# A change to a kernel

A Trainium2 kernel in raw Bass for eight cores. Each change is traced through the code before it is run; then its result is given, and at the end why.

## The inputs

The reference program's inputs, by name, type and shape, before any split over the cores:

~~~text
x: float32 [4, 512, 512]
ctx_1024: float32 [4, 512, 256]
g_xattn: float32 [2]
g_ffn: float32 [2]
L0_xattn_Wq: float32 [128, 256]
L0_xattn_bq: float32 [128]
L0_xattn_Wk: float32 [128, 256]
L0_xattn_bk: float32 [128]
L0_ffn_w_gate_up: float32 [4096, 512]
L0_ffn_w_down: float32 [512, 2048]
L1_xattn_Wq: float32 [512, 2048]
L1_xattn_Wk: float32 [256, 2048]
L1_xattn_Wv: float32 [256, 2048]
L1_xattn_Wo: float32 [2048, 512]
L1_xattn_gq: float32 [128]
L1_xattn_gk: float32 [128]
L1_ffn_gate_w: float32 [512, 8]
L1_ffn_w1: float32 [8, 512, 256]
L1_ffn_b1: float32 [8, 256]
L1_ffn_w2: float32 [8, 256, 512]
L1_ffn_b2: float32 [8, 512]
L1_ffn_shared_w1: float32 [512, 512]
L1_ffn_shared_b1: float32 [512]
L1_ffn_shared_w2: float32 [512, 512]
L1_ffn_shared_b2: float32 [512]
~~~

## The kernel

This version passes the check below. Parts that the changes do not touch are left out, as marked.

~~~python
from contextlib import ExitStack
import numpy as np
from concourse import mybir
F32 = mybir.dt.float32
F32R = mybir.dt.float32r
ALU = mybir.AluOpType
ACT = mybir.ActivationFunctionType
AX_X = mybir.AxisListType.X
CORES = 8
P = 128
B, S, D = 4, 512, 512
N = B * S // CORES
HALVES = S // N
T = N // P
SC = S // P
DC = D // P
CC = 256 // P
# ... lines 18 to 21 left out
H, HD = 16, 128
PAIRS = H // 2
QUADS = H // 4
E = 8
EXPERT_GROUPS = E + 2
EPS = 1e-5
TILE = 1024
COL_BQ, COL_BK, COL_GQ, COL_GK, COL_B1 = 4, 5, 6, 7, 8
NCOL = COL_B1 + EXPERT_GROUPS * IC
RAW_SLOTS, RING = 3, 4
WARM_UP, KEEP_WARM = 7, (6, 5)
# ... lines 33 to 42 stand in the diff
for _g in range(SWIGLU_GROUPS + 1):
    for _block in ([("g", _g), ("u", _g)] if _g < SWIGLU_GROUPS else []) + ([("d", _g - 1)] if _g else []):
        SWIGLU_ORDER += [_block] + SWIGLU_FILL.get(_block, [])
EVAC_ORDER = []
for _x in SWIGLU_ORDER:
    EVAC_ORDER.append(_x)
    if _x[0] in "gud" or (_x[0] == "K" and _x[2] == 3):
        EVAC_ORDER.append(("split", _x[:2]))
for _n in range(len(EVAC_ORDER) - 1, -1, -1):
    if EVAC_ORDER[_n][0] == "split":
        _m = _n + 1
# ... lines 54 to 65 stand in the diff
OUT_LAST = [(12, 1), (13, 1), (15, 0), (14, 1), (15, 1)]
OUT_ORDER = [x for h in range(1, H) for x in OUT_FIRST[h]] + OUT_LAST
QUERY_LEAD = 3
FIRST_RELEASES = {h: [("Wq", h // 2 + 1)] for h in range(1, 12, 2)}
SECOND_RELEASES = {h: [("Wo", h // 2 - 1)] for h in range(3, 10, 2)}
FIRST_RELEASES[14] = [("Wo", 4), ("Wq", 7)]
SECOND_RELEASES[15] = [("Wo", 5)]
ATTENTION_TILES = [("Wq", 1)] + [x for p in range(2, PAIRS) for x in (("Wq", p), ("Wo", p - 2))] + [
    ("Wo", PAIRS - 2), ("Wo", PAIRS - 1)]
EXPERT_TILES = [("w1", 0)] + [x for g in range(1, EXPERT_GROUPS) for x in (("w1", g), ("w2", g - 1))] + [
# ... lines 76 to 82 stand in the diff
    return LO_ON_VECTOR[:i + 1].count(LO_ON_VECTOR[i])
def wo_count(h, t):
    return OUT_ORDER.index((h, t)) + 1
def kv_at(task):
    return KV_TASKS.index(task)
def kv_done(n):
    return KV_BANK[:n + 1].count(KV_BANK[n])
def kv_count(kind, task):
    return [x[0] for x in KV_TASKS[:kv_at(task) + 1]].count(kind)
def three(nc, out, a_hi, a_lo, b_hi, b_lo, first, last):
    nc.tensor.matmul(out, a_hi, b_hi, start=first, stop=False)
    nc.tensor.matmul(out, a_hi, b_lo, start=False, stop=False)
    return nc.tensor.matmul(out, a_lo, b_hi, start=False, stop=last)
def expert_parts(g):
    return LAST_PARTS if g == EXPERT_GROUPS - 1 else [(t, slice(0, D)) for t in range(T)]
def f32(ap):
    return ap.bitcast(F32)
def build(nc, x_in, ctx_in, wa_in, wkv_in, wb_in, wc_in, wd_in, cols_in, gate_in, b2_in, out):
    ctx = ExitStack()
    with ctx:
        def sb(name, shape, dt=F32):
            return ctx.enter_context(nc.sbuf_tensor(name, shape, dt))
        def sem(name):
            return ctx.enter_context(nc.semaphore(name))
        X = sb("X", [P, T, D])
        XN = sb("XN", [P, T, D])
        P32 = XN
        RAW = sb("RAW", [P, RAW_SLOTS, TILE])
        SQ = sb("SQ", [P, 512])
        IDENT = sb("IDENT", [P, P])
        COLS = sb("COLS", [P, NCOL])
# ... lines 114 to 116 left out
        TG = sb("TG", [P, 4])
        GQK = sb("GQK", [P, 1])
        ONE = sb("ONE", [P, 2])
        WARM = sb("WARM", [P, 2])
# ... lines 121 to 126 left out
        SUMS = sb("SUMS", [P, SC])
        RSUM = sb("RSUM", [P, SC])
        NB = sb("NB", [P, T])
        SSK = sb("SSK", [P, SC, 4])
        RK = sb("RK", [P, SC, 4])
        VQ = sb("VQ", [P, 2 * T])
        SQ_Q = sb("SQ_Q", [P, 2 * HD])
        RQ = sb("RQ", [P, 2, 2, T])
        XTh = sb("XTh", [P, DC, N], F32R)
        XTl = sb("XTl", [P, DC, N], F32R)
# ... lines 137 to 140 left out
        KT = sb("KT", [P, H * 2 * S], F32R)
        V012 = sb("V012", [P, 3, 2, SC, 512], F32R)
        with nc.sbuf_tensor("WORK", [P, 4096], F32) as WORK:
            pass
        V3 = sb("V3", [P, 2, SC, 512], F32R)
        PS = ctx.enter_context(nc.psum_tensor("PS", [P, 8, 512], F32))
        CTh, CTl = (CP[:, k, :].rearrange("p (c n) -> p c n", c=CC) for k in range(2))
        PTh, PTl = (CP[:, k, :].rearrange("p (c n) -> p c n", c=SC) for k in range(2))
        K32 = WORK[:, 2048:4096].rearrange("p (t n) -> p t n", t=SC)
        def keys(h):
            return KT[:, 2 * S * h:2 * S * h + S], KT[:, 2 * S * h + S:2 * S * (h + 1)]
        def values(q):
            v = V012[:, q] if q < 3 else V3
            return v[:, 0], v[:, 1]
        warm = sem("warm")
        setup, cols_ld, x_ld, tanh_done, gqk_done = (sem(n) for n in ("setup", "cols_ld", "x_ld", "tanh_done", "gqk_done"))
        raw_ld = [sem(f"raw_ld{k}") for k in range(RAW_SLOTS)]
        w_hi, w_lo = sem("w_hi"), [sem("w_lo_pool"), sem("w_lo_vector")]
        ctx_ld = [sem(f"ctx_ld{c}") for c in range(CC)]
        ctx_hi, ctx_lo, wa_hi, wa_lo = (sem(n) for n in ("ctx_hi", "ctx_lo", "wa_hi", "wa_lo"))
# ... lines 161 to 168 stand in the diff
        g_mm, u_mm, silu, h32, h_hi, h_lo, d_mm, b_acc = (
            sem("b_" + n) for n in ("g_mm", "u_mm", "silu", "h32", "h_hi", "h_lo", "d_mm", "acc"))
        q_mm, q_cp, q_sq, qt_mm, q_hi, q_lo, vq, rq, s_mm, c_max, c_nb, c_exp, c_rsum, c_nrm, c_t_mm, c_t_hi, c_t_lo = (
            sem("c_" + n) for n in ("q_mm", "q_cp", "q_sq", "qt_mm", "q_hi", "q_lo", "vq", "rq", "s_mm", "max", "nb", "exp", "rsum", "nrm",
                                    "t_mm", "t_hi", "t_lo"))
        pv_mm, o_hi, o_lo, wo_mm, c_acc = (sem("c_" + n) for n in ("pv_mm", "o_hi", "o_lo", "wo_mm", "acc"))
        gate_ld, gate_hi, gate_lo, b2_hi, b2_lo, tri = (sem("d_" + n) for n in ("gate_ld", "gate_hi", "gate_lo", "b2_hi", "b2_lo", "tri"))
        lgt_mm, lgt, lg_mm, lg, gate_exp, gate_step, gates, gt_mm, gt_hi, gt_lo = (
            sem("d_" + n) for n in ("lgt_mm", "lgt", "lg_mm", "lg", "gate_exp", "gate_step", "gates", "gt_mm", "gt_hi", "gt_lo"))
        e1_mm, e32, e_hi, e_lo, e2_mm, d_acc, stored = (
            sem("d_" + n) for n in ("e1_mm", "e32", "e_hi", "e_lo", "e2_mm", "acc", "stored"))
        def tile_source(tile):
            kind, k = tile
            if kind in ("K", "V"):
# ... lines 183 to 199 left out
        def wait_tile(pe, tile):
            i = TILE_AT[tile]
            pe.wait_ge(w_lo[LO_ON_VECTOR[i]], lo_count(i))
        def tile_hi(act, i):
            slot, loads = raw_of(i)
            act.wait_ge(raw_ld[slot], 16 * loads)
            if i >= RING:
                act.wait_ge(*tile_done(TILES[i - RING]))
            nc.scalar.activation(W_hi[:, i % RING, :], RAW[:, slot, :], ACT.Copy).then_inc(w_hi, 1)
        def tile_lo(eng, ops, i):
            eng.wait_ge(w_hi, i + 1)
            ops.tensor_tensor(W_lo[:, i % RING, :], RAW[:, raw_of(i)[0], :], f32(W_hi[:, i % RING, :]),
                              ALU.subtract).then_inc(w_lo[LO_ON_VECTOR[i]], 1)
        def lo_after(eng, ops, tile):
            i = TILE_AT[tile] + RING
            if i < len(TILES) and LO_ON_VECTOR[i] == (ops is nc.vector):
                tile_lo(eng, ops, i)
        def tile_after(act, tile):
# ... lines 218 to 224 stand in the diff
            nc.vector.bn_aggr(MV[:, t, :], ST[:, t, :]).then_inc(ln_mv, 1)
        def ln_rsqrt(pool, k):
            for t in range(T):
                pool.wait_ge(ln_mv, T * k + t + 1)
                nc.gpsimd.tensor_scalar(VE[:, t:t + 1], MV[:, t, 1:2], EPS, None, ALU.add).then_inc(ln_ve, 1)
                pool.wait_ge(ln_ve, T * k + t + 1)
                nc.gpsimd.tensor_tensor(RSTD[:, t:t + 1], VE[:, t:t + 1], NHALF[:, 0:1], ALU.pow).then_inc(ln_rstd, 1)
        def ln_scale(dve, k, t):
            dve.wait_ge(ln_rstd, T * k + t + 1)
            nc.vector.tensor_scalar(XN[:, t, :], X[:, t, :], MV[:, t, 0:1], RSTD[:, t:t + 1], ALU.subtract,
                                    ALU.mult).then_inc(ln_xn, 1)
        def ln_transpose(pe, k, t):
            pe.wait_ge(ln_xn, T * k + t + 1)
            for c in range(DC):
                last = nc.tensor.transpose(PS[:, LN_BANKS[k][t], c * P:(c + 1) * P], XN[:, t, c * P:(c + 1) * P], IDENT[:, :])
            last.then_inc(ln_tr, 1)
        def ln_tile(k, t):
            rows = slice(t * P, (t + 1) * P)
            return PS[:, LN_BANKS[k][t], :].rearrange("p (c n) -> p c n", c=DC), XTh[:, :, rows], XTl[:, :, rows]
        def ln_hi_part(act, k, t):
            bank, hi, _ = ln_tile(k, t)
            act.wait_ge(ln_tr, T * k + t + 1)
            nc.scalar.activation(hi, bank, ACT.Copy).then_inc(ln_hi, 1)
        def ln_lo_part(dve, k, t):
            bank, hi, lo = ln_tile(k, t)
            dve.wait_ge(ln_hi, T * k + t + 1)
            nc.vector.tensor_tensor(lo, bank, f32(hi), ALU.subtract).then_inc(ln_lo, 1)
        def kv_tensor(pe, task):
# ... lines 253 to 260 stand in the diff
                for c in range(SC):
                    pe.wait_ge(k_norm, SC * q + c + 1)
                    last = nc.tensor.transpose(PS[:, bank, c * P:(c + 1) * P], K32[:, c, t * HD:(t + 1) * HD], IDENT[:, :])
            else:
                wait_tile(pe, (kind, q))
                wh, wl = parts((kind, q))
                for c in range(CC):
                    rows = slice(t * P, (t + 1) * P)
                    last = three(nc, PS[:, bank, :], CTh[:, c, rows], CTl[:, c, rows], wh[:, c * 512:(c + 1) * 512],
                                 wl[:, c * 512:(c + 1) * 512], c == 0, c == CC - 1)
            last.then_inc(kv_mm, 1)
        def kv_scalar(act, task):
            kind, q, t = task
            n = kv_at(task)
# ... lines 275 to 281 stand in the diff
                nc.scalar.activation(values(q)[0][:, t, :], bank, ACT.Copy).then_inc(v_hi, 1)
        def kv_vector(dve, task):
            kind, q, t = task
# ... lines 285 to 300 stand in the diff
                nc.vector.scalar_tensor_tensor(kl, bank, GQK[:, 0:1], f32(kh), ALU.mult, ALU.subtract).then_inc(
                    kv_free[KV_BANK[n]], 1)
            else:
                vh, vl = values(q)
                dve.wait_ge(v_hi, kv_count("V", task))
# ... lines 306 to 312 stand in the diff
            pool.wait_ge(k_rms, n)
            k = K32[:, t, :].rearrange("p (h d) -> p h d", h=4)
            nc.gpsimd.tensor_tensor(k, k, RK[:, t, :].unsqueeze(2).to_broadcast([P, 4, HD]), ALU.mult).then_inc(k_norm, 1)
        AP32 = WORK[:, 0:2048].rearrange("p (t n) -> p t n", t=SC)
        APTh = KT[:, 8192:10240].rearrange("p (c m) -> p c m", c=SC)
        APTl = KT[:, 10240:12288].rearrange("p (c m) -> p c m", c=SC)
        QKh = KT[:, 12288:13312].rearrange("p (j n) -> p j n", j=2)
        QKl = KT[:, 13312:14336].rearrange("p (j n) -> p j n", j=2)
        WAh = KT[:, 14336:14848].rearrange("p (c n) -> p c n", c=CC)
        WAl = KT[:, 14848:15360].rearrange("p (c n) -> p c n", c=CC)
# ... lines 323 to 325 left out
        def head_parts(h):
            at = 2 * S * h
            return KT[:, at:at + N], KT[:, at + N:at + 2 * N]
# ... lines 329 to 336 left out
        BIAS = [COLS[:, COL_BQ:COL_BQ + 1], COLS[:, COL_BK:COL_BK + 1]]
        A_QK_BANK = [2, 3]
        GATE_BANK, UP_BANK = [6, 4], [7, 5]
        Q_BANK, O_BANK, S_BANK, T_BANK = 2, 3, 4, 6
        LG_BANK, GT_BANK, E1_BANK, E2_BANK = 0, 1, [2, 3], [4, 6]
        Q32 = SQ
        LOG = SQ[:, 0:16].rearrange("p (t e) -> p t e", t=T)
        RANK = SQ[:, 16:32].rearrange("p (t e) -> p t e", t=T)
        GATES = SQ[:, 32:50].rearrange("p (t e) -> p t e", t=T)
        GS = SQ[:, 50:66].rearrange("p (t e) -> p t e", t=T)
        LGT = XN[0:E, 1, 0:N]
        LMAX, GSUM = SQ[:, 66:68], SQ[:, 68:70]
        CMP, CEQ = (SQ[:, 192 + 128 * k:320 + 128 * k].rearrange("p (t e j) -> p t e j", t=T, e=E) for k in range(2))
# ... lines 350 to 362 stand in the diff
                    if i >= RAW_SLOTS:
                        sp.wait_ge(w_lo[LO_ON_VECTOR[i - RAW_SLOTS]], lo_count(i - RAW_SLOTS))
                    sp.dma_start(RAW[:, raw_of(i)[0], :], tile_source(tile)).then_inc(raw_ld[raw_of(i)[0]], 16)
                    if tile == ("Wq", 0):
                        sp.dma_start(GATE_RAW[:, :, :], gate_in).then_inc(gate_ld, 16)
                        sp.dma_start(B2_RAW[:, :], b2_in).then_inc(gate_ld, 16)
                for n, (t, part) in enumerate(LAST_PARTS):
                    sp.wait_ge(d_acc, T * (EXPERT_GROUPS - 1) + n + 1)
                    sp.dma_start(out[t * P:(t + 1) * P, part], X[:, t, part]).then_inc(stored, 16)
                sp.wait_ge(stored, 16 * len(LAST_PARTS))
            @block.gpsimd
            def _(pool):
# ... lines 375 to 378 left out
                nc.gpsimd.memset(ONE[:, :], 1.0).then_inc(setup, 1)
# ... lines 380 to 385 left out
                def tile_after(tile):
                    lo_after(pool, nc.gpsimd, tile)
                def query_rms(p):
                    pool.wait_ge(q_sq, T * (p + 1))
                    nc.gpsimd.tensor_scalar(VQ[:, :], VQ[:, :], HD * EPS, None, ALU.add).then_inc(vq, 1)
                    pool.wait_ge(vq, p + 1)
                    if p >= 2:
# ... lines 393 to 408 stand in the diff
                    elif kind == "split":
                        if which[0] == ("d", SWIGLU_GROUPS - 2):
                            ln_rsqrt(pool, 2)
                        tile_after(which[0])
                tile_after(("V", 2))
                query_rms(0)
                tile_after(("Wq", 0))
                tile_after(("V", 3))
                for h in range(H):
                    if h % 2 and h + 1 < H:
                        query_rms((h + 1) // 2)
                    for tile in FIRST_RELEASES.get(h, []) + SECOND_RELEASES.get(h, []):
                        tile_after(tile)
                ln_rsqrt(pool, 3)
                tile_after(("Wo", PAIRS - 2))
                tile_after(("Wo", PAIRS - 1))
                for tile in EXPERT_TILES:
# ... lines 426 to 468 stand in the diff
                        act.wait_ge(d_mm, T * g)
                    nc.scalar.activation(QH[:, 0, :], H32, ACT.Copy).then_inc(h_hi, 1)
                for block_ in EVAC_ORDER:
                    kind, g = block_[:2]
                    if kind == "split":
                        tile_after(act, g)
                    elif kind == "g":
# ... lines 476 to 478 left out
                        nc.scalar.activation(SIL, PS[:, GATE_BANK[g % 2], :], ACT.Silu).then_inc(silu, 1)
# ... lines 480 to 487 left out
                def copy_queries(p, t):
# ... lines 489 to 492 left out
                    nc.scalar.activation(Q32[:, pair], PS[:, Q_BANK, pair], ACT.Copy).then_inc(q_cp, 1)
                def split_queries(p):
# ... lines 495 to 497 left out
                    nc.scalar.activation(QH[:, 0, :], PS[:, Q_BANK, :], ACT.Copy).then_inc(q_hi, 1)
                def exps(h, t):
# ... lines 500 to 502 left out
                    nc.scalar.activation(P32[:, t, :], PS[:, S_BANK + t, :], ACT.Exp, bias=NB[:, t:t + 1],
                                         scale=RQ[:, h // 2 % 2, h % 2, t:t + 1],
                                         accum_out=SUMS[:, t:t + 1]).then_inc(c_exp, 1)
                def head_hi(h):
                    act.wait_ge(pv_mm, h + 1)
                    nc.scalar.activation(head_parts(h)[0], PS[:, O_BANK, 0:N], ACT.Copy).then_inc(o_hi, 1)
# ... lines 509 to 513 left out
                tile_after(act, ("V", 2))
# ... lines 515 to 521 left out
                tile_after(act, ("Wq", 0))
# ... lines 523 to 526 left out
                tile_after(act, ("V", 3))
                for h in range(H):
# ... lines 529 to 551 left out
                    if h == 8:
# ... lines 553 to 555 left out
                        nc.scalar.activation(B2h, B2_RAW[:, :], ACT.Copy).then_inc(b2_hi, 1)
                head_hi(H - 1)
                act.wait_ge(warm, 2)
                nc.scalar.activation(WARM[:, 0:1], ONE[:, 0:1], ACT.Gelu).then_inc(warm, 1)
                tile_after(act, ("Wo", PAIRS - 2))
                def expert_hi(g):
# ... lines 562 to 564 left out
                    nc.scalar.activation(EH[g % 2][0].rearrange("p i n -> p (i n)"), E32[g % 2], ACT.Copy).then_inc(e_hi, 1)
# ... lines 566 to 569 left out
                nc.scalar.activation(LGT, PS[0:E, GT_BANK, 0:N], ACT.Copy).then_inc(lgt, 1)
                for g in range(EXPERT_GROUPS):
                    if g >= 2:
                        act.wait_ge(e_lo, g - 1)
                    for i in range(IC):
# ... lines 575 to 578 left out
                        nc.scalar.activation(E32[g % 2][:, i * N:(i + 1) * N], PS[:, E1_BANK[g % 2], i * N:(i + 1) * N], ACT.Gelu,
                                             bias=COLS[:, b1:b1 + 1]).then_inc(e32, 1)
# ... lines 581 to 585 left out
                    if g == 3:
                        act.wait_ge(gt_mm, 1)
                        nc.scalar.activation(GTh, PS[0:E + 1, GT_BANK, 0:N], ACT.Copy).then_inc(gt_hi, 1)
                    if g:
                        tile_after(act, ("w2", g - 1))
            @block.vector
            def _(dve):
                dve.wait_ge(raw_ld[1], 16)
                nc.vector.tensor_copy(WAh.rearrange("p c n -> p (c n)"), RAW[:, 1, 0:512]).then_inc(wa_hi, 1)
                dve.wait_ge(wa_hi, 1)
                nc.vector.tensor_tensor(WAl.rearrange("p c n -> p (c n)"), RAW[:, 1, 0:512],
                                        f32(WAh.rearrange("p c n -> p (c n)")), ALU.subtract).then_inc(wa_lo, 1)
                for c in range(CC):
# ... lines 599 to 608 stand in the diff
                for j in range(2):
# ... lines 610 to 658 stand in the diff
                late_keys = [("KT", QUADS - 1, j) for j in (2, 3)]
                for block_ in EVAC_ORDER:
                    kind, g = block_[:2]
                    if block_ in late_keys:
                        continue
                    if kind == "split":
                        lo_after(dve, nc.vector, g)
                    elif kind == "u":
# ... lines 667 to 670 left out
                        nc.vector.tensor_tensor(H32, SIL, PS[:, UP_BANK[g % 2], :], ALU.mult).then_inc(h32, 1)
# ... lines 672 to 691 left out
                def query_sums(p, t):
# ... lines 693 to 698 left out
                    for j in range(2):
                        q = Q32[:, (2 * t + j) * HD:(2 * t + j + 1) * HD]
                        last = nc.vector.scalar_tensor_tensor(SQ_Q[:, j * HD:(j + 1) * HD], q, 1.0, q, ALU.mult, ALU.mult,
                                                              accum_out=VQ[:, j * T + t:j * T + t + 1])
# ... lines 703 to 793 left out
                def gate_weights():
                    dve.wait_ge(gate_exp, 1)
                    rows = [P, T, E]
# ... lines 797 to 807 left out
                def add_expert(g):
                    for n, (t, part) in enumerate(expert_parts(g)):
# ... lines 810 to 812 left out
                        gate = TG[:, 3:4] if g in (0, EXPERT_GROUPS - 1) else GS[:, t, g - 1:g]
                        nc.vector.scalar_tensor_tensor(X[:, t, part], PS[:, expert_bank(g, n), part], gate, X[:, t, part],
                                                       ALU.mult, ALU.add).then_inc(d_acc, 1)
# ... lines 816 to 830 left out
            def _(pe):
                def keep_warm(products, bank):
                    for _ in range(products):
                        nc.tensor.matmul(PS[:, bank, 0:P], IDENT[:, :], IDENT[:, :], start=True, stop=True)
                pe.wait_ge(setup, 4)
                keep_warm(WARM_UP, 0)
                for c in range(CC):
                    for sem_, value, w, rows in ((ctx_hi, c + 1, WAh, CTh), (wa_lo, 1, WAl, CTh), (ctx_lo, c + 1, WAh, CTl)):
                        pe.wait_ge(sem_, value)
                        if c == 0:
                            pe.wait_ge(wa_hi, 1)
                        for j in range(2):
                            last = nc.tensor.matmul(PS[:, A_QK_BANK[j], :], w[:, c, j * P:(j + 1) * P], rows[:, c, :],
# ... lines 844 to 882 stand in the diff
                    kind, g = block_[:2]
                    if kind in ("K", "KT"):
                        kv_tensor(pe, block_)
                        continue
                    wait_tile(pe, block_)
                    wh, wl = parts(block_)
                    if kind == "d":
                        pe.wait_ge(h_lo, g + 1)
                        for t in range(T):
                            rows = slice(t * P, (t + 1) * P)
                            for i in range(IC):
                                last = three(nc, PS[:, t, :], Hh[:, i, rows], Hl[:, i, rows], wh[:, i * D:(i + 1) * D],
                                             wl[:, i * D:(i + 1) * D], g == 0 and i == 0, g == SWIGLU_GROUPS - 1 and i == IC - 1)
                            last.then_inc(d_mm, 1)
# ... lines 897 to 899 left out
                    bank = (GATE_BANK if kind == "g" else UP_BANK)[g % 2]
                    for i in range(IC):
                        for c in range(DC):
                            w = slice(c * GCOLS + i * P, c * GCOLS + (i + 1) * P)
                            last = three(nc, PS[:, bank, i * N:(i + 1) * N], wh[:, w], wl[:, w], XTh[:, c, :], XTl[:, c, :],
                                         c == 0, c == DC - 1)
                    last.then_inc(g_mm if kind == "g" else u_mm, 1)
                def queries(p, t):
# ... lines 908 to 911 left out
                    wait_tile(pe, ("Wq", p))
                    wh, wl = parts(("Wq", p))
                    rows = slice(t * P, (t + 1) * P)
                    for c in range(DC):
                        w = slice(c * 2 * HD, (c + 1) * 2 * HD)
                        last = three(nc, PS[:, Q_BANK, t * 2 * HD:(t + 1) * 2 * HD], XTh[:, c, rows], XTl[:, c, rows], wh[:, w],
                                     wl[:, w], c == 0, c == DC - 1)
                    last.then_inc(q_mm, 1)
                def queries_t(p):
                    pe.wait_ge(q_cp, T * (p + 1))
                    for j in range(2):
                        for t in range(T):
                            last = nc.tensor.transpose(PS[:, Q_BANK, j * N + t * P:j * N + (t + 1) * P],
                                                       Q32[:, (2 * t + j) * HD:(2 * t + j + 1) * HD], IDENT[:, :])
                    last.then_inc(qt_mm, 1)
                def scores(h):
                    kh, kl = keys(h)
                    pe.wait_ge(q_lo, h // 2 + 1)
                    for t in range(T):
                        if h:
                            pe.wait_ge(c_exp, T * (h - 1) + t + 1)
                        rows = slice(t * P, (t + 1) * P)
                        three(nc, PS[:, S_BANK + t, :], Qh[:, h % 2, rows], Ql[:, h % 2, rows], kh, kl, True, True).then_inc(s_mm, 1)
                def probs_t(h):
                    for j in range(2):
                        if h:
                            pe.wait_ge(c_t_lo, 2 * (h - 1) + j + 1)
                        for c in range(2):
                            for t in range(T):
                                if j == 0:
                                    pe.wait_ge(c_nrm, T * h + t + 1)
                                last = nc.tensor.transpose(PS[:, T_BANK + j, c * N + t * P:c * N + (t + 1) * P],
                                                           P32[:, t, (2 * j + c) * P:(2 * j + c + 1) * P], IDENT[:, :])
                        last.then_inc(c_t_mm, 1)
                def heads_out(h):
# ... lines 947 to 952 left out
                    for c in range(SC):
                        pe.wait_ge(c_t_lo, 2 * h + c // 2 + 1)
                        last = three(nc, PS[:, O_BANK, 0:N], vh[:, c, d], vl[:, c, d], PTh[:, c, :], PTl[:, c, :], c == 0,
                                     c == SC - 1)
                    last.then_inc(pv_mm, 1)
                def out_product(h, t):
# ... lines 959 to 962 left out
                    rows = slice(t * P, (t + 1) * P)
# ... lines 964 to 996 left out
                def expert_in(g):
# ... lines 998 to 1001 left out
                    for i in range(IC):
                        for c in range(DC):
                            w = slice(c * GCOLS + i * P, c * GCOLS + (i + 1) * P)
                            last = three(nc, PS[:, E1_BANK[g % 2], i * N:(i + 1) * N], wh[:, w], wl[:, w], XTh[:, c, :],
                                         XTl[:, c, :], c == 0, c == DC - 1)
                        last.then_inc(e1_mm, 1)
                def expert_out(g):
# ... lines 1009 to 1013 left out
                    for n, (t, part) in enumerate(expert_parts(g)):
                        rows = slice(t * P, (t + 1) * P)
# ... lines 1016 to 1019 left out
                        for i in range(IC):
                            w = slice(i * D + part.start, i * D + part.stop)
                            last = three(nc, PS[:, expert_bank(g, n), part], hh[:, i, rows], hl[:, i, rows], wh[:, w], wl[:, w],
                                         i == 0, i == IC - 1 and not last_g)
                        if last_g:
                            last = three(nc, PS[:, expert_bank(g, n), part], GTh[:, rows], GTl[:, rows], B2h[:, part],
# ... lines 1026 to 1032 left out
                for t in range(T):
                    rows = slice(t * P, (t + 1) * P)
                    pe.wait_ge(ln_lo, T * 3 + t + 1)
                    for c in range(DC):
                        last = three(nc, PS[0:E, GT_BANK, rows], GWh[:, c, :], GWl[:, c, :], XTh[:, c, rows], XTl[:, c, rows],
# ... lines 1038 to 1041 left out
                for t in range(T):
                    last = nc.tensor.transpose(PS[:, LG_BANK, t * E:(t + 1) * E], LGT[:, t * P:(t + 1) * P], IDENT[0:E, 0:E])
# ... lines 1044 to 1094 left out
~~~

## The check

Each version is built for the chip and then run in the instruction-level simulator with its race detector on. The run must end, and the outputs must be finite and agree with the reference within bounds. A version can fail by a data race, a semaphore race, a deadlock, NaN or inf, wrong values, a read of memory that it has not written, or a refusal by the build. The simulator fills memory that was never written with NaN and refuses most reads of bytes that still belong to an earlier tile. The race detector takes semaphore waits and drains, with what follows from them, as order. Queue order serves between TensorE's matmuls and transposes, except in the row-tile case below; on another engine it does not order a compute instruction's write after an earlier compute instruction's read, whatever the distance. It also counts as data races, when nothing orders them, two engines on one PSUM bank and 32-partition quadrant, reads included; two matmuls from different row tiles of one tiling mode into one bank and quadrant; and two Pool instructions in which different Q7 cores both read or both write the same 16 partitions, the cores being counted from each operand's start partition. A wait on an engine's compute instruction covers its earlier compute instructions. Most reads of SBUF or PSUM bytes last written under another tensor's name are refused, padding included.

## Change 1, to the kernel above

~~~diff
--- before.py
+++ after.py
@@ -33,10 +33,10 @@
 SWIGLU_FILL = {
     ("u", 1): [("KT", 0, 0), ("KT", 0, 1)], ("d", 0): [("KT", 0, 2), ("KT", 0, 3)],
     ("g", 2): [("K", 1, 0), ("K", 1, 1)], ("u", 2): [("K", 1, 2), ("K", 1, 3)],
-    ("u", 3): [("KT", 1, 0), ("KT", 1, 1)], ("d", 2): [("KT", 1, 2), ("KT", 1, 3)],
-    ("g", 4): [("K", 2, 0), ("K", 2, 1)], ("u", 4): [("K", 2, 2), ("K", 2, 3)],
-    ("u", 5): [("KT", 2, 0), ("KT", 2, 1)], ("d", 4): [("KT", 2, 2), ("KT", 2, 3)],
-    ("g", 6): [("K", 3, 0), ("K", 3, 1)], ("u", 6): [("K", 3, 2), ("K", 3, 3)],
+    ("d", 2): [("KT", 1, 0), ("KT", 1, 1)], ("g", 4): [("KT", 1, 2), ("KT", 1, 3), ("K", 2, 0)],
+    ("u", 4): [("K", 2, 1), ("K", 2, 2)], ("d", 3): [("K", 2, 3)],
+    ("d", 4): [("KT", 2, 0), ("KT", 2, 1)], ("g", 6): [("KT", 2, 2), ("KT", 2, 3), ("K", 3, 0)],
+    ("u", 6): [("K", 3, 1), ("K", 3, 2)], ("d", 5): [("K", 3, 3)],
     ("d", 6): [("KT", 3, j) for j in range(4)],
 }
 SWIGLU_ORDER = []
@@ -54,12 +54,12 @@
         while _m < len(EVAC_ORDER) and EVAC_ORDER[_m][0] == "KT":
             _m += 1
         EVAC_ORDER.insert(_m - 1, EVAC_ORDER.pop(_n))
-HEAD_FILL = [[("V", 0, 0)], [("V", 0, 1), ("V", 0, 2)], [("V", 0, 3)], [("K", 0, t) for t in range(4)],
-             [("V", 1, t) for t in range(4)]]
+HEAD_FILL = [("V", 0, t) for t in range(4)] + [("V", 1, t) for t in range(4)] + [("K", 0, t) for t in range(4)]
+HEAD_BANKS = [0, 1, 2, 3, 0, 1, 4, 5, 0, 1, 0, 1]
 GAP_FILL = [("V", 2, t) for t in range(4)] + [("V", 3, t) for t in range(4)]
-KV_TASKS = [x for x in sum(HEAD_FILL, []) + SWIGLU_ORDER + GAP_FILL if x[0] in ("K", "KT", "V")]
+KV_TASKS = [x for x in HEAD_FILL + SWIGLU_ORDER + GAP_FILL if x[0] in ("K", "KT", "V")]
 GAP_BANKS = [2, 3, 6, 7] + [2, 3, 6, 7, 3, 6, 7, 3]
-KV_BANK = [0] + [2 + n % 2 for n in range(1, len(KV_TASKS) - len(GAP_BANKS))] + GAP_BANKS
+KV_BANK = HEAD_BANKS + [2 + n % 2 for n in range(len(KV_TASKS) - len(HEAD_BANKS) - len(GAP_BANKS))] + GAP_BANKS
 OUT_FIRST = {h: [(h - 1, t) for t in range(T)] for h in range(1, H)}
 for _h, _late in ((9, []), (10, []), (11, []), (12, []), (13, [(8, 1), (9, 1)]), (14, [(10, 1)]), (15, [(11, 1)])):
     OUT_FIRST[_h] = [(_h - 1, 0)] + _late
@@ -76,7 +76,7 @@
     ("w2", EXPERT_GROUPS - 1)]
 LAST_PARTS = [(t, slice(0, D)) for t in range(T - 1)] + [(T - 1, slice(n * D // 2, (n + 1) * D // 2)) for n in range(2)]
 SWIGLU_TILES = [(x[0], x[1]) for x in SWIGLU_ORDER if x[0] in "gud" or (x[0] in ("K", "V") and x[2] == 3)]
-TILES = [("V", 0), ("K", 0), ("V", 1)] + SWIGLU_TILES + [("V", 2), ("Wq", 0), ("V", 3)] + ATTENTION_TILES + EXPERT_TILES
+TILES = [("V", 0), ("V", 1), ("K", 0)] + SWIGLU_TILES + [("V", 2), ("Wq", 0), ("V", 3)] + ATTENTION_TILES + EXPERT_TILES
 TILE_AT = {tile: i for i, tile in enumerate(TILES)}
 LO_ON_VECTOR = [tile[0] in ("g", "d", "w2") or tile in (("V", 0), ("K", 1), ("K", 2), ("V", 2)) for tile in TILES]
 def lo_count(i):
@@ -161,8 +161,9 @@
         ln_stat, ln_mv, ln_ve, ln_rstd, ln_xn, ln_tr, ln_hi, ln_lo = (
             sem("ln_" + n) for n in ("stat", "mv", "ve", "rstd", "xn", "tr", "hi", "lo"))
         kv_mm = sem("kv_mm")
-        kv_free = {bank: sem(f"kv_free{bank}") for bank in (0, 2, 3, 6, 7)}
-        k_sum, k_eps, k_rms, k_norm, v_hi, kt_hi = (sem(n) for n in ("k_sum", "k_eps", "k_rms", "k_norm", "v_hi", "kt_hi"))
+        kv_free = {bank: sem(f"kv_free{bank}") for bank in range(8)}
+        k_cp, k_sq, k_eps, k_rms, k_norm, v_hi, kt_hi = (
+            sem(n) for n in ("k_cp", "k_sq", "k_eps", "k_rms", "k_norm", "v_hi", "kt_hi"))
         a_qk_mm, a_qk_hi, a_qk_lo, a_e_mm, a_max, a_exp, a_rsum, a_nrm, a_t_mm, a_t_hi, a_t_lo, a_o_mm, a_acc = (
             sem("a_" + n) for n in ("qk_mm", "qk_hi", "qk_lo", "e_mm", "max", "exp", "rsum", "nrm", "t_mm", "t_hi", "t_lo",
                                     "o_mm", "acc"))
@@ -218,7 +219,8 @@
             i = TILE_AT[tile] + RING
             if i < len(TILES):
                 tile_hi(act, i)
-        LN_BANKS = [[0, 1], [4, 5], [4, 5], [4, 5]]
+        LN_BANKS = [[2, 3], [6, 7], [4, 5], [4, 5]]
+        MIX_BANK = 2
         def ln_stats(dve, k, t):
             nc.vector.bn_stats(ST[:, t, :], X[:, t, :]).then_inc(ln_stat, 1)
             dve.wait_ge(ln_stat, T * k + t + 1)
@@ -253,8 +255,10 @@
             kind, q, t = task
             n = kv_at(task)
             bank = KV_BANK[n]
-            if n in (1, 2):
+            if task in (("V", 0, 2), ("V", 0, 3)):
                 pe.wait_ge(a_qk_lo, 2)
+            if task in (("V", 1, 2), ("V", 1, 3)):
+                pe.wait_ge(a_t_lo, t - 1)
             if kv_done(n) > 1:
                 pe.wait_ge(kv_free[bank], kv_done(n) - 1)
             if kind == "KT":
@@ -275,7 +279,11 @@
             act.wait_ge(kv_mm, n + 1)
             bank = PS[:, KV_BANK[n], :]
             if kind == "K":
-                nc.scalar.activation(K32[:, t, :], bank, ACT.Copy).then_inc(kv_free[KV_BANK[n]], 1)
+                if q:
+                    act.wait_ge(kt_hi, 4 * q)
+                nc.scalar.activation(K32[:, t, :], bank, ACT.Copy).then_inc(k_cp, 1)
+                act.wait_ge(k_cp, SC * q + t + 1)
+                nc.scalar.activation(bank, bank, ACT.Square).then_inc(k_sq, 1)
             elif kind == "KT":
                 nc.scalar.activation(keys(4 * q + t)[0], bank, ACT.Copy, scale=GQK[:, 0:1]).then_inc(kt_hi, 1)
             else:
@@ -285,16 +293,11 @@
             n = kv_at(task)
             bank = PS[:, KV_BANK[n], :]
             if kind == "K":
-                dve.wait_ge(kv_free[KV_BANK[n]], kv_done(n))
+                dve.wait_ge(k_sq, SC * q + t + 1)
                 if q:
                     dve.wait_ge(k_rms, SC * (q - 1) + t + 1)
-                if q or t:
-                    dve.wait_ge(k_sum, SC * q + t)
-                for h in range(4):
-                    k = K32[:, t, h * HD:(h + 1) * HD]
-                    last = nc.vector.scalar_tensor_tensor(SQ[:, h * HD:(h + 1) * HD], k, 1.0, k, ALU.mult, ALU.mult,
-                                                          accum_out=SSK[:, t, h:h + 1])
-                last.then_inc(k_sum, 1)
+                nc.vector.tensor_reduce(SSK[:, t, :], bank.rearrange("p (h d) -> p h d", h=4), AX_X, ALU.add).then_inc(
+                    kv_free[KV_BANK[n]], 1)
             elif kind == "KT":
                 kh, kl = keys(4 * q + t)
                 dve.wait_ge(kt_hi, kv_count("KT", task))
@@ -306,7 +309,8 @@
                 nc.vector.tensor_tensor(vl[:, t, :], bank, f32(vh[:, t, :]), ALU.subtract).then_inc(kv_free[KV_BANK[n]], 1)
         def k_scale(pool, q, t):
             n = SC * q + t + 1
-            pool.wait_ge(k_sum, n)
+            at = kv_at(("K", q, t))
+            pool.wait_ge(kv_free[KV_BANK[at]], kv_done(at))
             nc.gpsimd.tensor_scalar(SSK[:, t, :], SSK[:, t, :], HD * EPS, None, ALU.add).then_inc(k_eps, 1)
             pool.wait_ge(k_eps, n)
             nc.gpsimd.tensor_tensor(RK[:, t, :], SSK[:, t, :], NHALF[:, 0:4], ALU.pow).then_inc(k_rms, 1)
@@ -350,13 +354,12 @@
         with nc.Block() as block:
             @block.sync
             def _(sp):
+                sp.dma_start(RAW[:, 0, 0:S], ctx_in[:, 0:S]).then_inc(ctx_ld[0], 16)
                 sp.dma_start(RAW[:, 1, 0:512], wa_in).then_inc(raw_ld[1], 16)
-                for c in range(CC):
-                    sp.dma_start(RAW[:, 0, c * S:(c + 1) * S], ctx_in[:, c * S:(c + 1) * S]).then_inc(ctx_ld[c], 16)
-                sp.dma_start(X[:, :, :], x_in.rearrange("(t p) d -> p t d", p=P)).then_inc(x_ld, 16)
-                sp.dma_start(COLS[:, :], cols_in).then_inc(cols_ld, 16)
+                sp.dma_start(RAW[:, 0, S:2 * S], ctx_in[:, S:2 * S]).then_inc(ctx_ld[1], 16)
                 for i, tile in enumerate(TILES):
                     if i == 1:
+                        sp.dma_start(X[:, :, :], x_in.rearrange("(t p) d -> p t d", p=P)).then_inc(x_ld, 16)
                         sp.wait_ge(ctx_lo, CC)
                     if i == 2:
                         sp.wait_ge(wa_lo, 1)
@@ -393,16 +396,13 @@
                         pool.wait_ge(c_exp, T * 2 * (p - 1))
                     nc.gpsimd.tensor_tensor(RQ[:, p % 2].rearrange("p h t -> p (h t)"), VQ[:, :], NHALF[:, 0:2 * T],
                                             ALU.pow).then_inc(rq, 1)
+                tile_lo(pool, nc.gpsimd, 1)
                 ln_rsqrt(pool, 0)
-                for i in range(RING):
-                    if not LO_ON_VECTOR[i]:
-                        tile_lo(pool, nc.gpsimd, i)
+                tile_lo(pool, nc.gpsimd, 2)
                 tile_after(("V", 0))
                 ln_rsqrt(pool, 1)
-                tile_after(("K", 0))
                 for t in range(SC):
                     k_scale(pool, 0, t)
-                tile_after(("V", 1))
                 for kind, *which in EVAC_ORDER:
                     if kind == "K":
                         k_scale(pool, *which)
@@ -426,43 +426,52 @@
                     tile_after(tile)
             @block.scalar
             def _(act):
+                act.dma_start(COLS[:, :], cols_in).then_inc(cols_ld, 16)
                 for c in range(CC):
                     act.wait_ge(ctx_ld[c], 16)
                     nc.scalar.activation(CTh[:, c, :], RAW[:, 0, c * S:(c + 1) * S], ACT.Copy).then_inc(ctx_hi, 1)
                 act.wait_ge(cols_ld, 16)
                 nc.scalar.activation(TG[:, :], COLS[:, 0:4], ACT.Tanh).then_inc(tanh_done, 1)
-                tile_hi(act, 0)
                 for j in range(2):
                     act.wait_ge(a_qk_mm, j + 1)
                     nc.scalar.activation(QKh[:, j, :], PS[:, A_QK_BANK[j], :], ACT.Identity, bias=BIAS[j]).then_inc(a_qk_hi, 1)
-                kv_scalar(act, HEAD_FILL[0][0])
-                tile_hi(act, 1)
-                for t in range(SC):
+                tile_hi(act, 0)
+                def attention_exp(t):
                     act.wait_ge(a_max, t + 1)
                     nc.scalar.activation(AP32[:, t, :], PS[:, 4 + t, :], ACT.Exp, bias=NMAX[:, t:t + 1],
                                          accum_out=SUMS[:, t:t + 1]).then_inc(a_exp, 1)
-                for t in range(T):
-                    ln_hi_part(act, 0, t)
-                for task in HEAD_FILL[1]:
-                    kv_scalar(act, task)
-                for c in range(SC):
+                def attention_hi(c):
                     act.wait_ge(a_t_mm, c + 1)
                     nc.scalar.activation(APTh[:, c, :], PS[:, 4 + c, :], ACT.Copy).then_inc(a_t_hi, 1)
-                for task in HEAD_FILL[2]:
-                    kv_scalar(act, task)
+                attention_exp(0)
+                attention_exp(1)
+                tile_hi(act, 1)
+                attention_exp(2)
+                attention_exp(3)
+                kv_scalar(act, ("V", 0, 0))
+                kv_scalar(act, ("V", 0, 1))
                 tile_hi(act, 2)
+                kv_scalar(act, ("V", 0, 2))
+                kv_scalar(act, ("V", 0, 3))
+                for c in range(SC):
+                    attention_hi(c)
+                kv_scalar(act, ("V", 1, 0))
+                for t in range(T):
+                    ln_hi_part(act, 0, t)
+                kv_scalar(act, ("V", 1, 1))
                 tile_hi(act, 3)
                 tile_after(act, ("V", 0))
-                for task in HEAD_FILL[3]:
-                    kv_scalar(act, task)
-                for t in range(T):
-                    ln_hi_part(act, 1, t)
-                kv_scalar(act, HEAD_FILL[4][0])
+                kv_scalar(act, ("V", 1, 2))
+                kv_scalar(act, ("V", 1, 3))
+                tile_after(act, ("V", 1))
+                kv_scalar(act, ("K", 0, 0))
+                kv_scalar(act, ("K", 0, 1))
+                ln_hi_part(act, 1, 0)
+                kv_scalar(act, ("K", 0, 2))
+                ln_hi_part(act, 1, 1)
+                kv_scalar(act, ("K", 0, 3))
+                nc.scalar.activation(WARM[:, 0:1], ONE[:, 0:1], ACT.Silu).then_inc(warm, 1)
                 tile_after(act, ("K", 0))
-                for task in HEAD_FILL[4][1:]:
-                    kv_scalar(act, task)
-                nc.scalar.activation(WARM[:, 0:1], ONE[:, 0:1], ACT.Silu).then_inc(warm, 1)
-                tile_after(act, ("V", 1))
                 def hidden_hi(g):
                     act.wait_ge(h32, g + 1)
                     if g:
@@ -599,10 +608,6 @@
                     dve.wait_ge(ctx_hi, c + 1)
                     nc.vector.tensor_tensor(CTl[:, c, :], RAW[:, 0, c * S:(c + 1) * S], f32(CTh[:, c, :]),
                                             ALU.subtract).then_inc(ctx_lo, 1)
-                dve.wait_ge(x_ld, 16)
-                for t in range(T):
-                    ln_stats(dve, 0, t)
-                tile_lo(dve, nc.vector, 0)
                 dve.wait_ge(cols_ld, 16)
                 nc.vector.tensor_scalar(GQK[:, :], COLS[:, COL_GQ:COL_GQ + 1], COLS[:, COL_GK:COL_GK + 1], float(np.sqrt(HD)),
                                         ALU.mult, ALU.mult).then_inc(gqk_done, 1)
@@ -610,49 +615,61 @@
                     dve.wait_ge(a_qk_hi, j + 1)
                     nc.vector.scalar_tensor_tensor(QKl[:, j, :], PS[:, A_QK_BANK[j], :], BIAS[j], f32(QKh[:, j, :]),
                                                    ALU.add, ALU.subtract).then_inc(a_qk_lo, 1)
-                for t in range(T):
-                    ln_scale(dve, 0, t)
-                kv_vector(dve, HEAD_FILL[0][0])
-                for t in range(SC):
+                tile_lo(dve, nc.vector, 0)
+                def attention_max(t):
                     dve.wait_ge(a_e_mm, t + 1)
                     nc.vector.tensor_reduce(NMAX[:, t:t + 1], PS[:, 4 + t, :], AX_X, ALU.max, negate=True).then_inc(a_max, 1)
-                for t in range(SC):
+                def attention_norm(t):
                     dve.wait_ge(a_exp, t + 1)
                     nc.vector.reciprocal(RSUM[:, t:t + 1], SUMS[:, t:t + 1]).then_inc(a_rsum, 1)
                     dve.wait_ge(a_rsum, t + 1)
                     nc.vector.tensor_scalar(AP32[:, t, :], AP32[:, t, :], RSUM[:, t:t + 1], None, ALU.mult).then_inc(a_nrm, 1)
-                for t in range(T):
-                    ln_lo_part(dve, 0, t)
-                for task in HEAD_FILL[1]:
-                    kv_vector(dve, task)
+                for t in range(SC):
+                    attention_max(t)
+                attention_norm(0)
+                attention_norm(1)
+                dve.wait_ge(x_ld, 16)
+                ln_stats(dve, 0, 0)
+                attention_norm(2)
+                attention_norm(3)
+                ln_stats(dve, 0, 1)
+                kv_vector(dve, ("V", 0, 0))
+                kv_vector(dve, ("V", 0, 1))
+                ln_scale(dve, 0, 0)
+                kv_vector(dve, ("V", 0, 2))
+                ln_scale(dve, 0, 1)
+                kv_vector(dve, ("V", 0, 3))
                 for c in range(SC):
                     dve.wait_ge(a_t_hi, c + 1)
                     nc.vector.tensor_tensor(APTl[:, c, :], PS[:, 4 + c, :], f32(APTh[:, c, :]), ALU.subtract).then_inc(a_t_lo, 1)
-                for task in HEAD_FILL[2]:
-                    kv_vector(dve, task)
+                for t in range(T):
+                    ln_lo_part(dve, 0, t)
+                kv_vector(dve, ("V", 1, 0))
+                kv_vector(dve, ("V", 1, 1))
                 tile_lo(dve, nc.vector, 3)
-                lo_after(dve, nc.vector, ("V", 0))
-                def residual(t, done, value, gate, acc):
+                def residual(t, done, value, gate, acc, bank=0):
                     dve.wait_ge(done, value)
-                    nc.vector.scalar_tensor_tensor(X[:, t, :], PS[:, t, :], TG[:, gate:gate + 1], X[:, t, :], ALU.mult,
+                    nc.vector.scalar_tensor_tensor(X[:, t, :], PS[:, bank + t, :], TG[:, gate:gate + 1], X[:, t, :], ALU.mult,
                                                    ALU.add).then_inc(acc, 1)
                 dve.wait_ge(tanh_done, 1)
-                for t in range(T):
-                    residual(t, a_o_mm, t + 1, 0, a_acc)
-                    dve.wait_ge(a_acc, t + 1)
-                    ln_stats(dve, 1, t)
-                for t in range(T):
-                    ln_scale(dve, 1, t)
-                for task in HEAD_FILL[3][:2]:
-                    kv_vector(dve, task)
-                for t in range(T):
-                    ln_lo_part(dve, 1, t)
-                for task in HEAD_FILL[4][:2]:
-                    kv_vector(dve, task)
+                residual(0, a_o_mm, 1, 0, a_acc, MIX_BANK)
+                dve.wait_ge(a_acc, 1)
+                ln_stats(dve, 1, 0)
+                kv_vector(dve, ("V", 1, 2))
+                ln_scale(dve, 1, 0)
+                kv_vector(dve, ("V", 1, 3))
+                residual(1, a_o_mm, 2, 0, a_acc, MIX_BANK)
+                dve.wait_ge(a_acc, 2)
+                ln_stats(dve, 1, 1)
+                kv_vector(dve, ("K", 0, 0))
+                ln_scale(dve, 1, 1)
+                ln_lo_part(dve, 1, 0)
+                kv_vector(dve, ("K", 0, 1))
+                ln_lo_part(dve, 1, 1)
+                lo_after(dve, nc.vector, ("V", 1))
+                kv_vector(dve, ("K", 0, 2))
+                kv_vector(dve, ("K", 0, 3))
                 lo_after(dve, nc.vector, ("K", 0))
-                for task in HEAD_FILL[3][2:] + HEAD_FILL[4][2:]:
-                    kv_vector(dve, task)
-                lo_after(dve, nc.vector, ("V", 1))
                 def hidden_lo(g):
                     dve.wait_ge(h_hi, g + 1)
                     nc.vector.tensor_tensor(QH[:, 1, :], H32, f32(QH[:, 0, :]), ALU.subtract).then_inc(h_lo, 1)
@@ -844,39 +861,43 @@
                                                     start=c == 0 and sem_ is ctx_hi, stop=c == CC - 1 and sem_ is ctx_lo)
                             if c == CC - 1 and sem_ is ctx_lo:
                                 last.then_inc(a_qk_mm, 1)
-                kv_tensor(pe, HEAD_FILL[0][0])
-                pe.wait_ge(a_qk_lo, 2)
+                for sem_, value, q, k in ((a_qk_hi, 2, QKh, QKh), (a_qk_lo, 1, QKl, QKh), (a_qk_lo, 2, QKh, QKl)):
+                    pe.wait_ge(sem_, value)
+                    for t in range(SC):
+                        last = nc.tensor.matmul(PS[:, 4 + t, :], q[:, 0, t * P:(t + 1) * P], k[:, 1, :], start=sem_ is a_qk_hi,
+                                                stop=k is QKl)
+                        if k is QKl:
+                            last.then_inc(a_e_mm, 1)
                 for t in range(SC):
-                    rows = slice(t * P, (t + 1) * P)
-                    three(nc, PS[:, 4 + t, :], QKh[:, 0, rows], QKl[:, 0, rows], QKh[:, 1, :], QKl[:, 1, :], True,
-                          True).then_inc(a_e_mm, 1)
-                pe.wait_ge(kv_free[0], 1)
-                for t in range(T):
-                    ln_transpose(pe, 0, t)
-                for task in HEAD_FILL[1]:
-                    kv_tensor(pe, task)
-                pe.wait_ge(a_nrm, SC)
+                    kv_tensor(pe, ("V", 0, t))
                 for c in range(SC):
                     for t in range(SC):
+                        if c == 0:
+                            pe.wait_ge(a_nrm, t + 1)
                         last = nc.tensor.transpose(PS[:, 4 + c, t * P:(t + 1) * P], AP32[:, t, c * P:(c + 1) * P], IDENT[:, :])
                     last.then_inc(a_t_mm, 1)
-                for task in HEAD_FILL[2]:
-                    kv_tensor(pe, task)
-                for t in range(T):
-                    pe.wait_ge(ln_lo, T)
+                kv_tensor(pe, ("V", 1, 0))
+                kv_tensor(pe, ("V", 1, 1))
+                for t in range(T):
+                    pe.wait_ge(kv_free[LN_BANKS[0][t]], 1)
+                    ln_transpose(pe, 0, t)
+                kv_tensor(pe, ("V", 1, 2))
+                kv_tensor(pe, ("V", 1, 3))
+                for t in range(T):
+                    pe.wait_ge(ln_lo, t + 1)
                     rows = slice(t * P, (t + 1) * P)
                     for c in range(DC):
                         if t == 0:
                             pe.wait_ge(a_t_lo, c + 1)
-                        last = three(nc, PS[:, t, :], XTh[:, c, rows], XTl[:, c, rows], APTh[:, c, :], APTl[:, c, :], c == 0,
-                                     c == DC - 1)
+                        last = three(nc, PS[:, MIX_BANK + t, :], XTh[:, c, rows], XTl[:, c, rows], APTh[:, c, :], APTl[:, c, :],
+                                     c == 0, c == DC - 1)
                     last.then_inc(a_o_mm, 1)
-                for task in HEAD_FILL[3]:
-                    kv_tensor(pe, task)
-                for t in range(T):
-                    ln_transpose(pe, 1, t)
-                for task in HEAD_FILL[4]:
-                    kv_tensor(pe, task)
+                kv_tensor(pe, ("K", 0, 0))
+                kv_tensor(pe, ("K", 0, 1))
+                ln_transpose(pe, 1, 0)
+                kv_tensor(pe, ("K", 0, 2))
+                ln_transpose(pe, 1, 1)
+                kv_tensor(pe, ("K", 0, 3))
                 pe.wait_ge(ln_lo, T * 2)
                 pe.wait_ge(a_acc, T)
                 for block_ in SWIGLU_ORDER:
~~~

### Trace

**Step 1. Hunks in order.**
- `SWIGLU_FILL`: the K and KT tasks of quads 1 to 3 move to other blocks.
- `HEAD_FILL` becomes flat; `HEAD_BANKS` is new; `KV_TASKS` and `KV_BANK` follow.
- `TILES`: the head becomes V0, V1, K0.
- Semaphores: `kv_free` for 8 banks; `k_cp` and `k_sq` replace `k_sum`.
- `LN_BANKS` changes and `MIX_BANK = 2` is new.
- `kv_tensor`: new waits for V0 and V1 tasks. `kv_scalar` for K: copy, then Square in place in PSUM. `kv_vector` for K: one `tensor_reduce`. `k_scale` waits on `kv_free`.
- SP: DMAs reordered; COLS moves to the ACT queue.
- Pool: the head is rewritten; two `tile_after` calls go.
- ACT, DVE and PE heads are rewritten.

**Step 2. Bank table.** `KV_TASKS` has 12 head tasks, 28 K/KT tasks and 8 gap tasks, 48 in all. `KV_BANK` is 12 + (48-12-12 = 24) + 12 = 48. KT(0,0) is entry 12 and takes bank 2. KT3 takes 2, 3, 6, 7 from `GAP_BANKS`. PE issues V00..V03, V10..V13, K00..K03, which is the list order, and ACT and DVE use the same order. The lengths agree.

**Step 3. Head banks: can PE overwrite something still being read?**
- V02 and V03 go to banks 2 and 3 behind `a_qk_lo` 2, the last read of those banks.
- V10 and V11 wait `kv_free` ≥ 1.
- The LN0 transposes wait `kv_free[2]` and `kv_free[3]` ≥ 1.
- V12 (bank 4) waits `a_t_lo` 1 and V13 (bank 5) waits `a_t_lo` 2, matching `PS[:, 4 + c, :]` for c = 0 and 1.
- The mix writes bank 2+t after `ln_lo` t+1.
- LN1 writes banks 6 and 7, after the mix has waited `a_t_lo` 4.
- g1 and u1 later use banks 4 and 5. PE has waited `a_acc` 2, and DVE issues `residual(1, ...)` after `kv_vector(dve, ("V", 1, 3))`; by the check's rule that wait covers the earlier DVE work.

No open access here.

**Step 4. The K path.** ACT reads the bank into K32, waits `k_cp`, then `nc.scalar.activation(bank, bank, ACT.Square)` writes fp32 to PSUM. The Trainium skill's PSUM page permits 4-byte writes by ScalarE. DVE waits `k_sq`, reduces [P,4,128] to [P,4] and increments `kv_free`; PE's next `kv_tensor` write to that bank waits for it. Pool waits the same increment, which also implies `k_cp`, so K32 is ready for its in-place scale. For q ≥ 1, `act.wait_ge(kt_hi, 4 * q)` puts the K32 rewrite after the transposes of the previous quad. SSK is guarded by `k_rms`. Every increment of `kv_free` shown now comes from DVE, in order. This path is sound.

**Step 5. Loads.** Tile 1 waits `ctx_lo` 2 and tile 2 waits `wa_lo`. X goes out after tile 0's DMA, and DVE waits `x_ld` before `ln_stats(dve, 0, 0)`. COLS is covered by `cols_ld` on ACT and DVE. Lines that define `raw_of` are left out, but the waits at i == 1 and i == 2 stay as they were.

**Step 6. Tile numbering.** `SWIGLU_ORDER` starts g0, u0, g1, u1, (KT00, KT01), d0, (KT02, KT03), g2, (K10, K11), u2, (K12, K13), d1. So `TILES` is: 0 V0, 1 V1, 2 K0, 3 g0, 4 u0, 5 g1, 6 u1, 7 d0, 8 g2, 9 u2, 10 K1, 11 d1.

`LO_ON_VECTOR` is true for g, d, w2, V0, K1, K2 and V2. Lo parts on Pool are therefore tiles 1, 2, 4, 6, 9 and so on; on DVE tiles 0, 3, 5, 7, 8, 10 and so on.

The mapping of `lo_after` is i = index + 4: V0 releases tile 4, V1 releases tile 5, K0 releases tile 6. In the old order K0 had index 1 and V1 index 2, so V1 released tile 6.

**Step 7. Who computes each early lo part?**
- Tile 0: DVE `tile_lo(dve, nc.vector, 0)`. Tile 3: `tile_lo(dve, nc.vector, 3)`.
- Tiles 1 and 2: Pool, explicit calls.
- Tile 4: Pool `tile_after(("V", 0))`.
- Tile 5 (g1): DVE `lo_after(dve, nc.vector, ("V", 1))`; the flag is true, so it is emitted.
- Tile 6 (u1): should come from the K0 release. DVE has `lo_after(dve, nc.vector, ("K", 0))`, but the condition is `LO_ON_VECTOR[i] == (ops is nc.vector)`, False == True, so nothing is emitted. On Pool, the diff removes both `tile_after(("K", 0))` and `tile_after(("V", 1))`, and adds only `tile_lo` 1 and 2.

Could the Pool loop over `EVAC_ORDER` supply it? Its splits name tiles from `SWIGLU_ORDER`: g0 gives tile 7, u0 tile 8, g1 tile 9. No split names ("K", 0), since K0 is only in `HEAD_FILL`. The hunk's 13 lines join directly to the printed `elif kind == "split"`, so no unseen line sits between. Nothing emits `tile_lo` for tile 6.

**Step 8. What follows at run time.** `w_lo_pool` gets increments for tiles 1, 2 and 4, so it reaches 3.
- PE, block u1: `wait_tile` waits `w_lo_pool` ≥ `lo_count(6)`, which is 4 (tiles 1, 2, 4, 6).
- The next Pool increment would be tile 9, at the g1 split. `tile_lo` there waits `w_hi` ≥ 10, which is ACT's `tile_hi(9)`.
- ACT's `tile_hi(9)` waits for tile 9's load. SP, at i = 9, waits `w_lo[LO_ON_VECTOR[6]]` ≥ `lo_count(6)` = 4, and stops.

So SP needs Pool's fourth increment, Pool needs ACT, and ACT needs SP. PE stays at u1. No other printed line increments `w_lo_pool`.

**Step 9. The moved SwiGLU fills, briefly.** K2 now has its tile after d3. K20 runs after g4 and needs that tile, which is released by the d2 split, already past. K3 is released by the d4 split in the same way. This order would not itself stall; the run does not get that far.

**Step 10. Weighing.** The banks, the K square path and the loads close. The missing lo part of tile 6 is certain on every schedule, since it is a matter of counts: 3 increments against a wait for 4. No race was found in the work before that point. The forecast is a hang: PE waits at u1 while SP, ACT and Pool wait on one another.

Verdict before the run: it deadlocks (chance of passing: 3 in 100).

### Result

The version deadlocked.

~~~text
DeadlockException: Deadlock detected!
simulate(): machine quiescent with 52 timeline(s) still parked — deadlock:
  core 0 I-1369: parked on SemWait { wait: SyncWait { sync_type: semaphore, id: 156, ant_name: Some("b_u_mm"), wait_mode: sem_ge_imm, wait_value: Some(2), wait_reg: None }, receive_overhead_ns: 11 }
  core 0 I-2473: parked on SemWait { wait: SyncWait { sync_type: semaphore, id: 110, ant_name: Some("w_lo_pool"), wait_mode: sem_ge_imm, wait_value: Some(4), wait_reg: None }, receive_overhead_ns: 29 }
~~~

## Trying a fix

Steps 7 and 8 found this: `w_lo_pool` at 4 is `lo_count(6)`, tile u1, whose lo part no engine issues. `b_u_mm` at 2 is the second up product, u1 itself. Pool must issue tile 6 before the `EVAC_ORDER` loop, keeping its tile order.

~~~diff
--- before.py
+++ after.py
@@ -404,4 +404,5 @@
                 for t in range(SC):
                     k_scale(pool, 0, t)
+                tile_after(("K", 0))
                 for kind, *which in EVAC_ORDER:
                     if kind == "K":
~~~

Pool now issues tiles 1, 2, 4, 6 and then 9, so the fourth increment belongs to u1. The call waits for `w_hi` 7, which ACT supplies through `tile_after(act, ("K", 0))` after the K0 products; none of those needs this lo part, so no new cycle forms. The remaining risk lies in the moved K and KT fills and the left-out lines, which the hang hid. The printed waits there close, so a pass is likely. Chance of passing: 88 in 100.

The patched version passed the check.

The run confirms that the missing call was the only thing the check refused; the patched version was not run on a chip. The patch cures the fault and gives up no part of the change. "Pool must issue tile 6 before the `EVAC_ORDER` loop" is too strict: anywhere after `ln_rsqrt(pool, 1)` and before tile 9, at the g1 split, would do. Directly before the four `k_scale` calls is another place.

## Why change 1 failed

The rule is the code's own: `lo_after` emits only if the engine that calls it matches `LO_ON_VECTOR` of the tile at index + `RING`. Before the change `("V", 1)` had index 2, and Pool's `tile_after(("V", 1))` supplied tile 6. With `("K", 0)` at index 2, that duty passed to a call Pool no longer had. A chip would hang too: no instruction makes the missing increment. Not run.

The trace in hindsight. The forecast was right. Steps 6 to 8 decided it, and they hold. Step 1 is too wide on the fills: the K1 and KT3 tasks keep their blocks, and only tasks of KT1, K2, KT2 and K3 move. Nothing in the verdict rests on that. Recounted: 48 tasks and 48 banks, tiles 0 to 11, Pool's 1, 2, 4, 6, 9, and Step 9's releases by the d2 and d4 splits all hold.

Step 5 rested on the left-out `raw_of`. Step 8's ACT leg passes left-out lines in the g block, but the missing Pool increment does not depend on them. The patched version keeps the banks, the Square in PSUM and the fill order, so its result clears them for the check.

To carry over. When a change reorders a tile list whose releases are keyed by index plus ring depth, list for each early tile which engine's call emits its low part under the new index, and match the number of increments to the first wait.
